# A change to a kernel

A Trainium2 kernel in raw Bass for eight cores. Each change is traced through the code before it is run; then its result is given, and at the end why.

## The inputs

From the reference program:

~~~python
kernel_name = 'mk_hybrid_d1_jaxref_r8_d0d799'
~~~

The reference program's inputs, by name, type and shape, before any split over the cores:

~~~text
L0_attn_a_x: float32 [4, 512, 256]
L0_attn_a_Wq_sem: float32 [128, 256]
L0_attn_a_Wk_sem: float32 [128, 256]
L0_attn_a_Wq_geo: float32 [128, 256]
L0_attn_a_Wk_geo: float32 [128, 256]
L0_attn_a_Wv: float32 [256, 256]
L0_attn_a_Wo: float32 [256, 256]
L0_attn_b_Wqg: float32 [256, 3072]
L0_attn_b_Wkv: float32 [256, 3072]
L0_attn_b_Wo: float32 [2048, 256]
L0_attn_b_ls_iaw: float32 [16]
L0_attn_b_ls_hws: float32 [16]
L0_ffn_w1: float32 [704, 256]
L0_ffn_w2: float32 [704, 256]
L0_ffn_w3: float32 [256, 704]
~~~

## The kernel

This version passes the check below. Parts that the changes do not touch are left out, as marked.

~~~python
from contextlib import ExitStack
import concourse.bass as bass
from concourse import mybir
F32 = mybir.dt.float32
F32R = mybir.dt.float32r
BF16 = mybir.dt.bfloat16
ALU = mybir.AluOpType
ACT = mybir.ActivationFunctionType
AX = mybir.AxisListType
P = 128
B, S, DM = 4, 512, 256
NCORES = 8
HALVES = NCORES // B
OWN = S // HALVES
TB, TO = S // P, OWN // P
KD = DM // P
H = 16
DH = 16
NG, GH = 4, 4
HALF = DH // 2
MROWS = 2
KROWS = 3 * DH
MASKED = -1e30
DK, DV = 64, 128
NPAIR = H // 2
PW = 2 * (DK + 2 * DV)
KC, VC, GC = 0, 2 * DK, 2 * DK + 2 * DV
QW = 2 * 2 * DK
FF = 704
NF = -(-FF // P)
FP = NF * P
LN_EPS, Q_EPS, NORM_EPS = 1e-5, 1e-8, 1e-12
def program(nc, x, consts, own, wqk, wv, wo_a, w12, w3, wb, wq, ls, out):
    ctx = ExitStack()
    with ctx:
        def sb(name, shape, dt=F32):
            return ctx.enter_context(nc.sbuf_tensor(name, shape, dt))
        def sem(name):
            return ctx.enter_context(nc.semaphore(name))
        xres = sb("xres", [P, TB, DM])
        xT_hi = sb("xT_hi", [P, KD, S], F32R)
        xT_lo = sb("xT_lo", [P, KD, S], F32R)
        big_hi = sb("big_hi", [P, 1536], F32R)
        big_lo = sb("big_lo", [P, 1536], F32R)
        wv_hi = sb("wv_hi", [P, KD, DM], F32R)
        wv_lo = sb("wv_lo", [P, KD, DM], F32R)
        woa_hi = sb("woa_hi", [P, KD, DM], F32R)
# ... lines 48 to 51 left out
        ones = sb("ones", [P, P])[:, :]
# ... lines 53 to 69 left out
        asum = sb("asum", [P, 3])
        total = sb("total", [P, 3])
# ... lines 72 to 77 left out
        def sa(name, shape, dt=F32):
            return region.enter_context(nc.sbuf_tensor(name, shape, dt))
        ffn_raw = sa("ffn_raw", [P, 3 * KD * FP])
        w12_raw = ffn_raw[:, 0:2 * KD * FP].rearrange("p (w k f) -> p w k f", w=2, k=KD)
# ... lines 82 to 84 left out
        U = sa("U", [P, 2 * GH * 1280])
        PT = U[:, :].rearrange("p (b g c) -> p b g c", b=2, g=GH)
        wqk_raw, wv_raw, woa_raw = U[:, 0:1536], U[:, 1536:2048], U[:, 2048:2560]
        trig = U[:, 2560:3584].rearrange("p (i t) -> p i t", i=2)
        rot = U[:, 3584:5632].rearrange("p (q y t) -> p q y t", q=2, y=2)
        parts = U[:, 5632:9728].rearrange("p (q a y t) -> p q a y t", q=2, a=2, y=2)
        vg = sa("vg", [P, TB, H, 2 * DH])
        OTs = sa("OTs", [P, 2, S])
        att = sa("att", [P, TB, DM])
        qs = sa("qs", [P, NG, GH, S], F32R)
        ks = sa("ks", [P, NG, GH, S], F32R)
# ... lines 96 to 136 left out
        psum = ctx.enter_context(nc.psum_tensor("psum", [P, 8 * 512], F32))
        bank = [psum[:, i * 512:(i + 1) * 512] for i in range(8)]
        x_in = [sem(f"x_in{h}") for h in range(2)]
        (ident_in, mask_in, ones_in, trig_in, wv_in, woa_in, ls_in, y_out) = (sem(n) for n in (
            "ident_in", "mask_in", "ones_in", "trig_in", "wv_in", "woa_in", "ls_in", "y_out"))
        wqk_in = [sem(f"wqk_in{k}") for k in range(KD)]
        ffn_in = [sem(f"ffn_in{w}") for w in range(3)]
        (half_set, warm_set, mask_zero, bf_const, qs_zero, wq_hi, wq_lo0, wq_lo1, wa_hi, wa_lo) = (sem(n) for n in (
            "half_set", "warm_set", "mask_zero", "bf_const", "qs_zero", "wq_hi", "wq_lo0", "wq_lo1", "wa_hi", "wa_lo"))
        (as_done, as_tot, tot_out, thr_set, below_set, wq_set) = (sem(n) for n in (
            "as_done", "as_tot", "tot_out", "thr_set", "below_set", "wq_set"))
        (ln_stats, ln_mv, ln_eps, ln_rstd, ln_xn, ln_tp, ln_hi, ln_lo) = (sem(n) for n in (
            "ln_stats", "ln_mv", "ln_eps", "ln_rstd", "ln_xn", "ln_tp", "ln_hi", "ln_lo"))
        (pj_mm, pj_t, pj_rot, pj_hi, pj_lo, v_mm, v_out, vg_pad, ks_ones) = (sem(n) for n in (
            "pj_mm", "pj_t", "pj_rot", "pj_hi", "pj_lo", "v_mm", "v_out", "vg_pad", "ks_ones"))
        stack_in = [sem(f"stack_in{g}") for g in range(NG)]
        (p1_mm, p1_red, m_split, m_tr, m_copied) = (sem(n) for n in (
            "p1_mm", "p1_red", "m_split", "m_tr", "m_copied"))
# ... lines 155 to 174 left out
        (nsq_set, npow_set, norm_set, weight_set, tanh_set, factor_set, x_b) = (sem(n) for n in (
            "nsq_set", "npow_set", "norm_set", "weight_set", "tanh_set", "factor_set", "x_b"))
        block = ctx.enter_context(nc.Block())
        P1_BANKS = [(0, (3,)), (1, (0, 2)), (6, (1,))]
        P2_BANKS = [(2, (0,)), (3, (1, 3)), (4, (2,))]
        P2_AT = [0, 512, 1024, 896]
        OT_BANK, TR_BANK = 5, 7
        V_BANKS, OUT_BANKS = [0, 1], [2, 3]
        PJ_BANKS = ((2, 3, 4), (5, 6, 7))
        STEPS = NG * GH
        LAG = 6
        STACKED = 12 * 16
        def split_view(w, k, q):
            return w[:, k * 768 + q * 384:k * 768 + (q + 1) * 384].rearrange("p (y s c) -> p y s c", y=3, s=2)
        def wqk_of(k, q):
            return wqk_raw[:, k * 768:(k + 1) * 768].rearrange("p (s y q c) -> p q y s c", s=2, y=3, q=2)[:, q]
        DOWN_BANKS = [4, 7]
        V_AT, XB, YB, ZB = 0, 2, 3, 4
        SIM_BANKS = [5, 6]
        def out_bank(n):
            return ZB if n < H - 1 else XB
        AGG_BANKS = [7, 5]
        KSS_BANK, KSS_AT = 5, OWN
        NSS_BANK, NSS_AT = 7, OWN
        LN_TILES = (TB, TB, TB, TO)
        LN_BEFORE = (0, TB, 2 * TB, 3 * TB, 3 * TB + TO)
        OWN_BANK = 7
        LN_BANKS = ((0, 1), (5, 6), (5, 6), (5, 6))
        FFN_TOK = (S, OWN)
        def ln_rows(u):
            return xres if u < 3 else res
        def ln_out(u):
            return (xT_hi, xT_lo) if u < 3 else (xo_hi, xo_lo)
        def ln_half(u, h):
            n = LN_TILES[u] // 2
            return range(n * h, n * (h + 1)), slice(n * P * h, n * P * (h + 1)), LN_BEFORE[u] + n * (h + 1)
        def wcols(w, k, c, n):
            return w[:, k * PW + c:k * PW + c + n]
        def stack_rows(eng, g, s):
            q, at = g // 2, 64 * s + 32 * (g % 2)
            slots = ((0, 2), (1,)) if s == 0 else ((0, 1), (2,))
            for a in range(2):
                for y in (1, 0):
                    if a == 0:
                        eng.wait_ge(pj_hi, 2 * q + (1 if y else 2))
                    else:
                        eng.wait_ge(pj_lo, 2 * q + (1 if y else 2))
                    for slot in slots[a]:
                        row = slot * DH + y * HALF
                        eng.dma_start((qs, ks)[s][row:row + HALF, g, :, :].rearrange("p h t -> p (h t)").bitcast(F32),
                                      parts[at:at + 32, q, a, y]).then_inc(stack_in[g], 16)
        @block.sync
        def _(sp):
            for h in range(2):
                tiles = ln_half(0, h)[0]
                sp.dma_start(xres[:, tiles.start:tiles.stop, :],
                             x.rearrange("(t p) c -> p t c", p=P)[:, tiles.start:tiles.stop, :]).then_inc(x_in[h], 16)
            sp.dma_start(ident, consts[:, 0:P]).then_inc(ident_in, 16)
            for k in range(KD):
                sp.dma_start(wqk_raw[:, k * 768:(k + 1) * 768], wqk[k * P:(k + 1) * P, :]).then_inc(wqk_in[k], 16)
            sp.dma_start(trig, consts[:, 3 * P:3 * P + 2 * S].rearrange("p (i c) -> p i c", i=2)).then_inc(trig_in, 16)
            sp.dma_start(ones, consts[:, 2 * P:3 * P]).then_inc(ones_in, 16)
            sp.dma_start(wv_raw.rearrange("p (k c) -> p k c", k=KD),
                         wv.rearrange("(k p) c -> p k c", p=P)).then_inc(wv_in, 16)
            sp.wait_ge(mask_zero, 1)
            sp.dma_start(maskrow[:, S - P:S], consts[:, P:2 * P]).then_inc(mask_in, 16)
            sp.dma_start(woa_raw.rearrange("p (k c) -> p k c", k=KD),
                         wo_a.rearrange("(k p) c -> p k c", p=P)).then_inc(woa_in, 16)
            sp.wait_ge(ks_ones, 2)
            sp.wait_ge(qs_zero, 2)
            sp.dma_start(w12_raw[:, 0], w12[0].rearrange("(k p) f -> p k f", p=P)).then_inc(ffn_in[0], 16)
            stack_rows(sp, 0, 0)
            stack_rows(sp, 1, 0)
            stack_rows(sp, 1, 1)
            for g in (2, 3):
                stack_rows(sp, g, 0)
                stack_rows(sp, g, 1)
            sp.dma_start(w12_raw[:, 1], w12[1].rearrange("(k p) f -> p k f", p=P)).then_inc(ffn_in[1], 16)
            sp.dma_start(w3_raw, w3.rearrange("(f p) c -> p f c", p=P)).then_inc(ffn_in[2], 16)
            sp.dma_start(ls_sb[:, :, :], ls).then_inc(ls_in, 16)
            sp.dma_start(own_sb[:, :], own).then_inc(ls_in, 16)
            sp.dma_start(headsum[:, :], consts[:, 3 * P + 2 * S:3 * P + 2 * S + 2]).then_inc(ls_in, 16)
            sp.wait_ge(wq_set, 3)
            for p in range(NPAIR):
                if p >= 2:
                    sp.wait_ge(w_hi_set, 2 * (p - 1))
                    sp.wait_ge(w_lo_set, 4 * (p - 1))
                sp.dma_start(w_raw[p % 2][:, :], wb[p]).then_inc(wb_in[p % 2], 16)
                if p % 2 == 0:
                    if p:
                        sp.wait_ge(qw_hi_set, p // 2)
                        sp.wait_ge(qw_lo_set, p // 2)
                    sp.dma_start(qw_raw[:, :], wq[p // 2]).then_inc(qw_in, 16)
            for t in range(TO):
                sp.wait_ge(x_f, 2 + t + 1)
                sp.dma_start(out[t * P:(t + 1) * P, :], res[:, t, :]).then_inc(y_out, 16)
            sp.wait_ge(y_out, TO * 16)
        @block.gpsimd
        def _(pool):
            pool.memset(expo[:, 0:8], -0.5).then_inc(half_set, 1)
            pool.memset(expo[:, 8:16], -0.25).then_inc(half_set, 1)
            pool.memset(eps[:, :], LN_EPS).then_inc(half_set, 1)
            pool.memset(maskrow[:, 0:S - P], 0.0).then_inc(mask_zero, 1)
            pool.memset(vg[:, :, :, :], 0.0).then_inc(vg_pad, 1)
            pool.wait_ge(vg_pad, 1)
            pool.memset(vg[:, :, :, DH:DH + 1], 1.0).then_inc(vg_pad, 1)
            pool.memset(ks[:, 2:NG, :, :].bitcast(F32), 1.0).then_inc(ks_ones, 1)
            pool.wait_ge(half_set, 3)
            def ln_rstd_of(u):
                for h in range(2):
                    tiles, _, done = ln_half(u, h)
                    at = slice(tiles.start, tiles.stop)
                    pool.wait_ge(ln_mv, done)
                    pool.tensor_tensor(varied[:, at], mv[:, at, 1], eps[:, at], ALU.add).then_inc(ln_eps, 1)
                    pool.wait_ge(ln_eps, 2 * u + h + 1)
                    pool.tensor_tensor(rstd[:, at], varied[:, at], expo[:, at], ALU.pow).then_inc(ln_rstd, 1)
            ln_rstd_of(0)
            for k in range(KD):
                pool.wait_ge(wq_hi, KD + k + 1)
                pool.tensor_tensor(split_view(big_lo, k, 1), wqk_of(k, 1), split_view(big_hi, k, 1).bitcast(F32),
                                   ALU.subtract).then_inc(wq_lo1, 1)
            pool.wait_ge(wa_hi, 1)
            pool.tensor_tensor(wv_lo[:, :, :].rearrange("p k c -> p (k c)"), wv_raw,
                               wv_hi[:, :, :].rearrange("p k c -> p (k c)").bitcast(F32), ALU.subtract).then_inc(wa_lo, 1)
            pool.wait_ge(wa_hi, 2)
            pool.tensor_tensor(woa_lo[:, :, :].rearrange("p k c -> p (k c)"), woa_raw,
                               woa_hi[:, :, :].rearrange("p k c -> p (k c)").bitcast(F32), ALU.subtract).then_inc(wa_lo, 1)
            def thresholds():
                pool.wait_ge(tot_out, 1)
                pool.tensor_scalar(thr[:, 0, :], total[:, :], 1.0 / (FF * DM), Q_EPS, ALU.mult, ALU.add).then_inc(thr_set, 1)
                pool.wait_ge(thr_set, 1)
                pool.tensor_scalar(thr[:, 1, :], thr[:, 0, :], 0.5, None, ALU.mult).then_inc(thr_set, 1)
                pool.tensor_scalar(thr[:, 2, :], thr[:, 0, :], -0.5, None, ALU.mult).then_inc(thr_set, 1)
                pool.wait_ge(thr_set, 3)
            def below(w):
                pool.tensor_scalar(quantized[w], raw[w], thr[:, 2, w:w + 1], None, ALU.is_lt).then_inc(below_set, 1)
# ... lines 311 to 345 left out
            def query_norms(p):
                pool.wait_ge(qmax_set, p + 1)
                pool.tensor_tensor(qinv[:, :], qss[:, :], expo[:, 0:4], ALU.pow).then_inc(qpow_set, 1)
# ... lines 349 to 353 left out
            def value_norms(p):
                pool.wait_ge(vmax_set, p + 1)
                pool.tensor_tensor(kvinv[:, 8:16], kvss[:, 8:16], expo[:, 8:16], ALU.pow).then_inc(vpow_set, 1)
# ... lines 357 to 393 left out
        def _(act):
            act.preload_act_table(ACT.Exp)
            act.wait_ge(warm_set, 2)
            for i in range(2):
                act.activation(qs[:, 2 * i:2 * i + 2].rearrange("p k h t -> p (k h t)"), zero[:, :].broadcast_to([P, 2 * GH * S]),
                               ACT.Copy).then_inc(qs_zero, 1)
            for q in range(2):
                for k in range(KD):
                    if q == 0:
                        act.wait_ge(wqk_in[k], 16)
                    act.activation(split_view(big_hi, k, q), wqk_of(k, q), ACT.Copy).then_inc(wq_hi, 1)
            def ln_high(u):
                for h in range(2):
                    tokens = ln_half(u, h)[1]
                    n = tokens.stop - tokens.start
                    act.wait_ge(ln_tp, 2 * u + h + 1)
                    act.activation(ln_out(u)[0][:, :, tokens], bank[LN_BANKS[u][h]][:, 0:KD * n].rearrange("p (k t) -> p k t", k=KD),
                                   ACT.Copy).then_inc(ln_hi, 1)
            ln_high(0)
            act.wait_ge(mask_in, 16)
            act.activation(ident_b[:, :], ident, ACT.Copy).then_inc(bf_const, 1)
            act.activation(mask_b[:, :], maskrow[:, S - P:S], ACT.Copy).then_inc(bf_const, 1)
            act.wait_ge(wv_in, 16)
            act.activation(wv_hi[:, :, :].rearrange("p k c -> p (k c)"), wv_raw, ACT.Copy).then_inc(wa_hi, 1)
            def sum_weights(w):
                act.wait_ge(ffn_in[w], 16)
                act.activation(quantized[w], raw[w], ACT.Abs, accum_out=asum[:, w:w + 1]).then_inc(as_done, 1)
            def parts_high(q):
                act.wait_ge(pj_rot, q + 1)
                act.activation(parts[:, q, 0, 1].bitcast(F32R), rot[:, q, 1], ACT.Copy).then_inc(pj_hi, 1)
                act.wait_ge(pj_mm, 3 * q + 3)
                act.activation(parts[:, q, 0, 0].bitcast(F32R), bank[PJ_BANKS[q][2]], ACT.Copy).then_inc(pj_hi, 1)
            parts_high(0)
            stack_rows(act, 0, 1)
            parts_high(1)
            act.wait_ge(vg_pad, 2)
            for i in range(2):
                act.wait_ge(v_mm, i + 1)
                act.activation(vg[:, 2 * i:2 * i + 2, :, 0:DH], bank[V_BANKS[i]].rearrange("p (t h d) -> p t h d", t=2, d=DH),
                               ACT.Copy).then_inc(v_out, 1)
            act.wait_ge(woa_in, 16)
            act.activation(woa_hi[:, :, :].rearrange("p k c -> p (k c)"), woa_raw, ACT.Copy).then_inc(wa_hi, 1)
            sum_weights(0)
            def max_out(k):
                act.wait_ge(m_tr, k + 1)
                if k >= 1:
                    act.wait_ge(m_in[k - 1], 16)
                act.activation(mT[:, :], bank[TR_BANK][0:MROWS * GH * TB, 0:P], ACT.Copy).then_inc(m_copied, 1)
                act.wait_ge(m_copied, k + 1)
                act.wait_ge(p1_red, 12 * (k + 1))
                act.dma_start(qs[KROWS:KROWS + MROWS, k, :, :].rearrange("p h t -> p (h t)").bitcast(F32), mT[:, :]).then_inc(m_in[k], 16)
            def exps(u):
                k, g = divmod(u, GH)
                for j in range(3):
                    act.wait_ge(p2_mm, 3 * u + j + 1)
                    if g == 0 and j == 0:
                        if k >= 2:
                            act.wait_ge(pv_mm, k - 1)
                        elif k == 1:
                            for q in range(NG):
                                act.wait_ge(stack_in[q], STACKED)
                        else:
                            act.wait_ge(wa_lo, 2)
                            act.wait_ge(wq_lo1, KD)
                            act.wait_ge(pj_lo, 4)
                    n = (512, 512, 256)[j]
                    act.activation(PT[:, k % 2, g, 512 * j:512 * j + n], bank[2 + j][:, 0:n], ACT.Exp,
                                   scale=float(DH) ** -0.5).then_inc(p2_exp, 1)
            def ot_out(k):
                act.wait_ge(pv_mm, k + 1)
                if k >= 2:
                    act.wait_ge(ot_tr, k - 1)
                act.activation(OTs[:, k % 2], bank[OT_BANK], ACT.Copy).then_inc(ot_copied, 1)
            def attended_high(c):
                act.wait_ge(at_tr, c + 1)
                act.activation(xT_hi[:, c, :], bank[TR_BANK], ACT.Copy).then_inc(at_hi, 1)
            max_out(0)
            for u in range(STEPS):
                exps(u)
                if u % 4 == 2 and u // 4 + 1 < NG:
                    max_out(u // 4 + 1)
                if u in (8, 9):
                    sum_weights(u - 7)
                if u == 12:
                    act.wait_ge(as_tot, 1)
                    act.activation(total[:, :], bank[0][:, 0:3], ACT.Copy).then_inc(tot_out, 1)
                if u % 4 == 2 and u >= 6:
                    ot_out((u - 6) // 4)
                if u == 13:
                    attended_high(0)
            ot_out(NG - 1)
            attended_high(1)
            act.wait_ge(ls_in, 3 * 16)
            act.activation(head[:, 0, :], ls_sb[:, 0, :], ACT.Exp).then_inc(ls_exp, 1)
            act.activation(head[:, 3, :], ls_sb[:, 1, :], ACT.Exp).then_inc(ls_exp, 1)
            act.preload_act_table(ACT.Sigmoid)
            def ffn_act(v):
                n_tok = FFN_TOK[v]
                ln_high(2 * v + 1)
                def high(f):
                    n = NF * v + f
                    act.wait_ge(hid_set, n + 1)
                    if f >= 3:
                        act.wait_ge(dn_mm, (NF - 1) * v + f - 2)
                    act.activation(big_hi[:, (f % 3) * S:(f % 3) * S + n_tok], hid[:, f % 2, 0:n_tok], ACT.Copy).then_inc(hi_set, 1)
                for f in range(NF):
                    n = NF * v + f
# ... lines 501 to 563 left out
            def norm_tanh(p):
                act.wait_ge(norm_set, p + 1)
                act.activation(norm[:, 1], norm[:, 0], ACT.Tanh).then_inc(tanh_set, 1)
# ... lines 567 to 604 left out
        def _(dve):
            def ln_stat(u, h):
                tiles, _, done = ln_half(u, h)
                for t in tiles:
                    dve.bn_stats(stats[:, t, :], ln_rows(u)[:, t, :]).then_inc(ln_stats, 1)
                dve.wait_ge(ln_stats, done)
                for t in tiles:
                    dve.bn_aggr(mv[:, t, :], stats[:, t, :]).then_inc(ln_mv, 1)
            def ln_norm(u):
                for h in range(2):
                    tiles = ln_half(u, h)[0]
                    dve.wait_ge(ln_rstd, 2 * u + h + 1)
                    if u >= 1:
                        dve.wait_ge(ln_tp, 2 * u)
                    for t in tiles:
                        dve.tensor_scalar(xn[:, t, :], ln_rows(u)[:, t, :], mv[:, t, 0:1], rstd[:, t:t + 1],
                                          ALU.subtract, ALU.mult).then_inc(ln_xn, 1)
            def ln_low(u):
                hi, lo = ln_out(u)
                for h in range(2):
                    tokens = ln_half(u, h)[1]
                    n = tokens.stop - tokens.start
                    dve.wait_ge(ln_hi, 2 * u + h + 1)
                    dve.tensor_tensor(lo[:, :, tokens], bank[LN_BANKS[u][h]][:, 0:KD * n].rearrange("p (k t) -> p k t", k=KD),
                                      hi[:, :, tokens].bitcast(F32), ALU.subtract).then_inc(ln_lo, 1)
            dve.memset(xT_lo[:, 0, :].bitcast(F32), 0.0).then_inc(warm_set, 1)
            dve.memset(zero[:, :], 0.0).then_inc(warm_set, 1)
            dve.memset(ks[:, 0:2, :, :].bitcast(F32), 1.0).then_inc(ks_ones, 1)
            for h in range(2):
                dve.wait_ge(x_in[h], 16)
                ln_stat(0, h)
            ln_norm(0)
            for k in range(KD):
                dve.wait_ge(wq_hi, k + 1)
                dve.tensor_tensor(split_view(big_lo, k, 0), wqk_of(k, 0), split_view(big_hi, k, 0).bitcast(F32),
                                  ALU.subtract).then_inc(wq_lo0, 1)
            ln_low(0)
            dve.wait_ge(trig_in, 16)
            for q in range(2):
                geo, swapped, plain = (bank[i] for i in PJ_BANKS[q])
                dve.wait_ge(pj_mm, 3 * q + 1)
                dve.tensor_tensor(rot[:, q, 0], geo, trig[:, 0], ALU.mult).then_inc(pj_t, 1)
                dve.wait_ge(pj_mm, 3 * q + 2)
                dve.tensor_tensor(rot[:, q, 1], swapped, trig[:, 1], ALU.mult).then_inc(pj_t, 1)
                dve.wait_ge(pj_t, 2 * q + 2)
                dve.tensor_tensor(rot[:, q, 1], rot[:, q, 1], rot[:, q, 0], ALU.add).then_inc(pj_rot, 1)
                dve.wait_ge(pj_hi, 2 * q + 1)
                dve.tensor_tensor(parts[:, q, 1, 1].bitcast(F32R), rot[:, q, 1], parts[:, q, 0, 1], ALU.subtract).then_inc(pj_lo, 1)
                dve.wait_ge(pj_hi, 2 * q + 2)
                dve.tensor_tensor(parts[:, q, 1, 0].bitcast(F32R), plain, parts[:, q, 0, 0], ALU.subtract).then_inc(pj_lo, 1)
            def ternary(w):
                dve.wait_ge(below_set, w + 1)
                dve.scalar_tensor_tensor(quantized[w], raw[w], thr[:, 1, w:w + 1], quantized[w].bitcast(F32),
                                         ALU.is_gt, ALU.subtract).then_inc(wq_set, 1)
            def row_max(n):
                g = n % GH
                for j, (to, its) in enumerate(P1_BANKS):
# ... lines 662 to 664 left out
                    if 3 * n + j >= 2:
                        dve.wait_ge(p1_red, 3 * n + j - 1)
                    c = 0
                    for it in its:
# ... lines 669 to 673 left out
            def split_max(k):
                n = GH * TB
                dve.wait_ge(p1_red, 12 * (k + 1))
                if k >= 1:
                    dve.wait_ge(m_tr, k)
                dve.tensor_scalar(m2[:, 0:n], mx[:, :], -1.0, None, ALU.mult).then_inc(m_split, 1)
                dve.wait_ge(m_split, 2 * k + 1)
                dve.scalar_tensor_tensor(m2[:, n:2 * n], mx[:, :], -1.0, m2[:, 0:n].bitcast(F32), ALU.mult, ALU.subtract).then_inc(m_split, 1)
            def normalise(k):
                ot = bank[TR_BANK].rearrange("p (t g c) -> p t g c", t=TB, g=GH)
                dve.wait_ge(ot_tr, k + 1)
                if k >= 1:
                    dve.wait_ge(att_set, k)
                dve.reciprocal(rden[:, :, :], ot[:, :, :, DH:DH + 1].rearrange("p t g o -> p t (g o)")).then_inc(den_inv, 1)
                dve.wait_ge(den_inv, k + 1)
                dve.tensor_tensor(att[:, :, k * GH * DH:(k + 1) * GH * DH].rearrange("p t (g d) -> p t g d", g=GH), ot[:, :, :, 0:DH],
                                  rden[:, :, :].rearrange("p t (g o) -> p t g o", o=1).broadcast_to([P, TB, GH, DH]),
                                  ALU.mult).then_inc(att_set, 1)
            def attended_low(c):
                dve.wait_ge(at_hi, c + 1)
                dve.tensor_tensor(xT_lo[:, c, :], bank[TR_BANK], xT_hi[:, c, :].bitcast(F32), ALU.subtract).then_inc(at_lo, 1)
            dve.wait_ge(mask_in, 16)
            for n in range(STEPS):
                row_max(n)
                if n % GH == GH - 1:
                    split_max(n // GH)
                if n == 14:
                    normalise(0)
            normalise(1)
            ternary(0)
            attended_low(0)
            ternary(1)
            normalise(2)
            ternary(2)
            normalise(3)
            attended_low(1)
            for r in range(2):
                dve.wait_ge(oa_mm, r + 1)
                rows = xres[:, 2 * r:2 * r + 2, :]
                dve.tensor_tensor(rows, bank[OUT_BANKS[r]].rearrange("p (t c) -> p t c", t=2), rows, ALU.add).then_inc(x_a, 1)
                dve.wait_ge(x_a, r + 1)
                ln_stat(1, r)
            ln_norm(1)
            ln_low(1)
            dve.wait_ge(ls_exp, 2)
            dve.tensor_scalar(head[:, 0, :], head[:, 0, :], 1.0, None, ALU.add).then_inc(r_set, 1)
            dve.wait_ge(r_set, 1)
            dve.reciprocal(head[:, 1, :], head[:, 0, :]).then_inc(r_set, 1)
# ... lines 722 to 919 left out
        def _(pe):
            def ln_transpose(u):
                for h in range(2):
                    tiles, _, done = ln_half(u, h)
                    pe.wait_ge(ln_xn, done)
                    for k in range(KD):
                        for i, t in enumerate(tiles):
                            c = (k * len(tiles) + i) * P
                            last = pe.transpose(bank[LN_BANKS[u][h]][:, c:c + P], xn[:, t, k * P:(k + 1) * P], ident)
                    last.then_inc(ln_tp, 1)
            def split_product(to, left, right):
                for i, (a, b) in enumerate(((0, 0), (0, 1), (1, 0))):
                    for k in range(KD):
                        last = pe.matmul(to, left(k)[a], right(k)[b], start=(i == 0 and k == 0), stop=(i == 2 and k == KD - 1))
                return last
            pe.wait_ge(warm_set, 1)
            for _ in range(16):
                pe.matmul(bank[TR_BANK], xT_lo[:, 0, 0:P], xT_lo[:, 0, :], start=True, stop=True)
            def keep_warm(n, to):
                for _ in range(n):
                    pe.matmul(bank[to], woa_hi[:, 0, 0:P], woa_hi[:, :, :].rearrange("p k c -> p (k c)"), start=True, stop=True)
            pe.wait_ge(ident_in, 16)
            ln_transpose(0)
            def project_parts(q):
                for m, y in enumerate((1, 2, 0)):
                    to = bank[PJ_BANKS[q][m]]
                    for i, (w, xt) in enumerate(((big_hi, xT_hi), (big_hi, xT_lo), (big_lo, xT_hi))):
                        if q == 0 and m == 0:
                            pe.wait_ge((ln_hi, ln_lo, wq_lo0)[i], 2)
                        if q == 1 and m == 0 and i == 2:
                            pe.wait_ge(wq_lo1, KD)
                        for k in range(KD):
                            if m == 0 and i == 0:
                                pe.wait_ge(wq_hi, KD * q + k + 1)
                            c = k * 768 + q * 384 + y * P
                            last = pe.matmul(to, w[:, c:c + P], xt[:, k, :], start=(i == 0 and k == 0), stop=(i == 2 and k == KD - 1))
                    last.then_inc(pj_mm, 1)
            project_parts(0)
            project_parts(1)
            pe.wait_ge(wa_lo, 1)
            for t in range(TB):
                last = split_product(bank[V_BANKS[t // 2]][:, (t % 2) * DM:(t % 2 + 1) * DM],
# ... lines 962 to 965 left out
            def scores1(n):
                k, g = divmod(n, GH)
                if g == 0:
                    pe.wait_ge(stack_in[k], STACKED)
                if n == 0:
                    pe.wait_ge(v_out, 2)
                    pe.wait_ge(pj_t, 4)
                for j, (to, its) in enumerate(P1_BANKS):
                    if n:
                        pe.wait_ge(p1_red, 3 * n + j - 2)
                    to, c = bank[to], 0
                    for it in its:
# ... lines 978 to 981 left out
            def scores2(u):
                k, g = divmod(u, GH)
                if g == 0:
                    pe.wait_ge(m_in[k], 16)
                    if k == 0:
                        pe.wait_ge(bf_const, 2)
                for j, (to, jts) in enumerate(P2_BANKS):
                    if u:
                        pe.wait_ge(p2_exp, 3 * u + j - 2)
                    to, c = bank[to], 0
# ... lines 992 to 998 left out
                    pe.matmul(diagonals, mask_b[:, :], ident_b[:, :] if n == 1 else ident_b[:, :].rearrange(
                        "p (o c) -> p o c", o=1).broadcast_to([P, 2, P]), start=False, stop=True,
                              skip_group_check=True).then_inc(p2_mm, 1)
            def values(k, i):
                pe.wait_ge(p2_exp, 3 * GH * (k + 1))
                if i == 0 and k >= 1:
                    pe.wait_ge(ot_copied, k)
                for jt in (2 * i, 2 * i + 1):
                    w = S - jt * P
                    for g in range(GH):
                        last = pe.matmul(bank[OT_BANK][2 * DH * g:2 * DH * (g + 1), jt * P:S], vg[:, jt, GH * k + g, :],
                                         PT[:, k % 2, g, P2_AT[jt]:P2_AT[jt] + w], start=(jt == 0), stop=(jt == TB - 1),
                                         skip_group_check=True)
                if i:
                    last.then_inc(pv_mm, 1)
            def transpose_max(k):
                pe.wait_ge(m_split, 2 * k + 2)
                if k >= 1:
                    pe.wait_ge(m_copied, k)
                if k == NG - 1:
                    pe.wait_ge(att_set, 1)
                pe.transpose(bank[TR_BANK][0:MROWS * GH * TB, 0:P], m2[:, :].bitcast(F32), ident).then_inc(m_tr, 1)
            def transpose_values(k):
                pe.wait_ge(ot_copied, k + 1)
                pe.wait_ge(m_copied, min(NG, NG - 1 + k))
                if k >= 1:
                    pe.wait_ge(att_set, k)
                if k >= 2:
                    pe.wait_ge(at_lo, k // 2)
                for t in range(TB):
                    last = pe.transpose(bank[TR_BANK][:, t * P:(t + 1) * P], OTs[:, k % 2, t * P:(t + 1) * P], ident)
                last.then_inc(ot_tr, 1)
            def transpose_attended(c):
                pe.wait_ge(att_set, 2 * c + 2)
                for t in range(TB):
                    last = pe.transpose(bank[TR_BANK][:, t * P:(t + 1) * P], att[:, t, c * P:(c + 1) * P], ident)
                last.then_inc(at_tr, 1)
            for n in range(STEPS + LAG + 2):
# ... lines 1037 to 1045 left out
                    values((n - 11) // GH, 1)
                if n >= 13 and n % GH == 1:
                    transpose_values((n - 13) // GH)
                if n == 18:
                    pe.wait_ge(as_done, 3)
                    pe.wait_ge(p1_red, 3 * STEPS)
                    pe.matmul(bank[0][:, 0:3], ones, asum[:, :], start=True, stop=True).then_inc(as_tot, 1)
                    transpose_attended(0)
            def attention_out(c, r):
                pe.wait_ge(at_lo, c + 1)
                for t in (2 * r, 2 * r + 1):
                    for i, (x_t, w) in enumerate(((xT_hi, woa_hi), (xT_hi, woa_lo), (xT_lo, woa_hi))):
                        last = pe.matmul(bank[OUT_BANKS[r]][:, (t % 2) * DM:(t % 2 + 1) * DM], x_t[:, c, t * P:(t + 1) * P], w[:, c, :],
                                         start=(c == 0 and t % 2 == 0 and i == 0), stop=(c == KD - 1 and i == 2), skip_group_check=True)
                if c == KD - 1:
                    last.then_inc(oa_mm, 1)
# ... lines 1062 to 1120 left out
            def weights(p, c, n):
                return lambda k: (wcols(w_hi[p % 2], k, c, n), wcols(w_lo[p % 2], k, c, n))
            def batch_tokens(k):
                return xT_hi[:, k, :], xT_lo[:, k, :]
            def own_tokens(k):
                return xo_hi[:, k, :], xo_lo[:, k, :]
# ... lines 1127 to 1272 left out
    plain, swapped = heads * HALF + d, heads * HALF + (d + HALF // 2) % HALF
# ... lines 1274 to 1280 left out
    consts = np.concatenate([np.eye(P), np.where(i[None, :] > i[:, None], MASKED, 0.0), np.ones((P, P)),
                             np.cos(angle), np.sin(angle) * sign, of_head], axis=1)
# ... lines 1283 to 1289 left out
    w12 = np.zeros((2, DM, FP), np.float32)
# ... lines 1291 to 1299 left out
def kernel(**inputs):
# ... lines 1301 to 1305 left out
    args = {k: nc.dram_tensor("in_" + k, v.shape, mybir.dt.from_np(v.dtype), kind="ExternalInput").ap() for k, v in cores[0].items()}
    out = nc.dram_tensor("out_x", (OWN, DM), F32, kind="ExternalOutput").ap()
# ... lines 1308 to 1311 left out
~~~

## The check

Each version is built for the chip and then run in the instruction-level simulator with its race detector on. The run must end, and the outputs must be finite and agree with the reference within bounds. A version can fail by a data race, a semaphore race, a deadlock, NaN or inf, wrong values, a read of memory that it has not written, or a refusal by the build. The simulator fills memory that was never written with NaN and refuses most reads of bytes that still belong to an earlier tile. The race detector takes semaphore waits and drains, with what follows from them, as order. Queue order serves between TensorE's matmuls and transposes, except in the row-tile case below; on another engine it does not order a compute instruction's write after an earlier compute instruction's read, whatever the distance. It also counts as data races, when nothing orders them, two engines on one PSUM bank and 32-partition quadrant, reads included; two matmuls from different row tiles of one tiling mode into one bank and quadrant; and two Pool instructions in which different Q7 cores both read or both write the same 16 partitions, the cores being counted from each operand's start partition. A wait on an engine's compute instruction covers its earlier compute instructions. Most reads of SBUF or PSUM bytes last written under another tensor's name are refused, padding included.

## Change 1, to the kernel above

~~~diff
--- before.py
+++ after.py
@@ -40,8 +40,8 @@
         xres = sb("xres", [P, TB, DM])
         xT_hi = sb("xT_hi", [P, KD, S], F32R)
         xT_lo = sb("xT_lo", [P, KD, S], F32R)
-        big_hi = sb("big_hi", [P, 1536], F32R)
-        big_lo = sb("big_lo", [P, 1536], F32R)
+        big_hi = sb("big_hi", [P, 2048], F32R)
+        big_lo = sb("big_lo", [P, 2048], F32R)
         wv_hi = sb("wv_hi", [P, KD, DM], F32R)
         wv_lo = sb("wv_lo", [P, KD, DM], F32R)
         woa_hi = sb("woa_hi", [P, KD, DM], F32R)
@@ -86,8 +86,8 @@
         PT = U[:, :].rearrange("p (b g c) -> p b g c", b=2, g=GH)
         wqk_raw, wv_raw, woa_raw = U[:, 0:1536], U[:, 1536:2048], U[:, 2048:2560]
         trig = U[:, 2560:3584].rearrange("p (i t) -> p i t", i=2)
-        rot = U[:, 3584:5632].rearrange("p (q y t) -> p q y t", q=2, y=2)
-        parts = U[:, 5632:9728].rearrange("p (q a y t) -> p q a y t", q=2, a=2, y=2)
+        rot = U[:, 3584:5632].rearrange("p (u y t) -> p u y t", u=2, y=2)
+        parts = U[:, 5632:9728].rearrange("p (g a t) -> p g a t", g=NG, a=2)
         vg = sa("vg", [P, TB, H, 2 * DH])
         OTs = sa("OTs", [P, 2, S])
         att = sa("att", [P, TB, DM])
@@ -141,8 +141,10 @@
             "ident_in", "mask_in", "ones_in", "trig_in", "wv_in", "woa_in", "ls_in", "y_out"))
         wqk_in = [sem(f"wqk_in{k}") for k in range(KD)]
         ffn_in = [sem(f"ffn_in{w}") for w in range(3)]
-        (half_set, warm_set, mask_zero, bf_const, qs_zero, wq_hi, wq_lo0, wq_lo1, wa_hi, wa_lo) = (sem(n) for n in (
-            "half_set", "warm_set", "mask_zero", "bf_const", "qs_zero", "wq_hi", "wq_lo0", "wq_lo1", "wa_hi", "wa_lo"))
+        (half_set, warm_set, mask_zero, bf_const, qs_zero, trig_one, wq_zero, wa_hi, wa_lo) = (sem(n) for n in (
+            "half_set", "warm_set", "mask_zero", "bf_const", "qs_zero", "trig_one", "wq_zero", "wa_hi", "wa_lo"))
+        wq_hi = [sem(f"wq_hi{k}") for k in range(KD)]
+        wq_lo = [sem(f"wq_lo{k}") for k in range(KD)]
         (as_done, as_tot, tot_out, thr_set, below_set, wq_set) = (sem(n) for n in (
             "as_done", "as_tot", "tot_out", "thr_set", "below_set", "wq_set"))
         (ln_stats, ln_mv, ln_eps, ln_rstd, ln_xn, ln_tp, ln_hi, ln_lo) = (sem(n) for n in (
@@ -175,19 +177,22 @@
         (nsq_set, npow_set, norm_set, weight_set, tanh_set, factor_set, x_b) = (sem(n) for n in (
             "nsq_set", "npow_set", "norm_set", "weight_set", "tanh_set", "factor_set", "x_b"))
         block = ctx.enter_context(nc.Block())
-        P1_BANKS = [(0, (3,)), (1, (0, 2)), (6, (1,))]
-        P2_BANKS = [(2, (0,)), (3, (1, 3)), (4, (2,))]
+        P1_BANKS = [(4, (3,)), (5, (0, 2)), (6, (1,))]
+        P2_BANKS = [(0, (0,)), (1, (1, 3)), (2, (2,))]
         P2_AT = [0, 512, 1024, 896]
-        OT_BANK, TR_BANK = 5, 7
-        V_BANKS, OUT_BANKS = [0, 1], [2, 3]
-        PJ_BANKS = ((2, 3, 4), (5, 6, 7))
+        OT_BANK, TR_BANK = 3, 7
+        V_BANKS, OUT_BANKS = [2, 3], [4, 5]
+        PJ_BANKS = ((2, 3), (4, 5), (6, 7), (0, 1))
         STEPS = NG * GH
         LAG = 6
-        STACKED = 12 * 16
-        def split_view(w, k, q):
-            return w[:, k * 768 + q * 384:k * 768 + (q + 1) * 384].rearrange("p (y s c) -> p y s c", y=3, s=2)
-        def wqk_of(k, q):
-            return wqk_raw[:, k * 768:(k + 1) * 768].rearrange("p (s y q c) -> p q y s c", s=2, y=3, q=2)[:, q]
+        STACKED = 6 * 16
+        PLAIN, SWAPPED = 0, 1
+        def of_groups(w, k, kind, y):
+            tiles = w[:, k * 1024:(k + 1) * 1024].rearrange("p (g i s y c) -> p g i s y c", g=NG, i=2, s=2, y=2)
+            return tiles[:, :, kind, :, y, :]
+        def wqk_of(k, m):
+            return wqk_raw[:, k * 768:(k + 1) * 768].rearrange("p (s m g c) -> p m g s c", s=2, m=3, g=NG)[:, m]
+        WQK = ((PLAIN, 0, 0), (PLAIN, 1, 1), (SWAPPED, 1, 2))
         DOWN_BANKS = [4, 7]
         V_AT, XB, YB, ZB = 0, 2, 3, 4
         SIM_BANKS = [5, 6]
@@ -211,18 +216,12 @@
         def wcols(w, k, c, n):
             return w[:, k * PW + c:k * PW + c + n]
         def stack_rows(eng, g, s):
-            q, at = g // 2, 64 * s + 32 * (g % 2)
             slots = ((0, 2), (1,)) if s == 0 else ((0, 1), (2,))
             for a in range(2):
-                for y in (1, 0):
-                    if a == 0:
-                        eng.wait_ge(pj_hi, 2 * q + (1 if y else 2))
-                    else:
-                        eng.wait_ge(pj_lo, 2 * q + (1 if y else 2))
-                    for slot in slots[a]:
-                        row = slot * DH + y * HALF
-                        eng.dma_start((qs, ks)[s][row:row + HALF, g, :, :].rearrange("p h t -> p (h t)").bitcast(F32),
-                                      parts[at:at + 32, q, a, y]).then_inc(stack_in[g], 16)
+                eng.wait_ge((pj_hi, pj_lo)[a], g + 1)
+                for slot in slots[a]:
+                    eng.dma_start((qs, ks)[s][slot * DH:(slot + 1) * DH, g, :, :].rearrange("p h t -> p (h t)").bitcast(F32),
+                                  parts[64 * s:64 * (s + 1), g, a]).then_inc(stack_in[g], 16)
         @block.sync
         def _(sp):
             for h in range(2):
@@ -232,7 +231,9 @@
             sp.dma_start(ident, consts[:, 0:P]).then_inc(ident_in, 16)
             for k in range(KD):
                 sp.dma_start(wqk_raw[:, k * 768:(k + 1) * 768], wqk[k * P:(k + 1) * P, :]).then_inc(wqk_in[k], 16)
-            sp.dma_start(trig, consts[:, 3 * P:3 * P + 2 * S].rearrange("p (i c) -> p i c", i=2)).then_inc(trig_in, 16)
+            sp.wait_ge(trig_one, 1)
+            for r in (32, 96):
+                sp.dma_start(trig[r:r + 32], consts[r:r + 32, 3 * P:3 * P + 2 * S].rearrange("p (i c) -> p i c", i=2)).then_inc(trig_in, 16)
             sp.dma_start(ones, consts[:, 2 * P:3 * P]).then_inc(ones_in, 16)
             sp.dma_start(wv_raw.rearrange("p (k c) -> p k c", k=KD),
                          wv.rearrange("(k p) c -> p k c", p=P)).then_inc(wv_in, 16)
@@ -243,13 +244,9 @@
             sp.wait_ge(ks_ones, 2)
             sp.wait_ge(qs_zero, 2)
             sp.dma_start(w12_raw[:, 0], w12[0].rearrange("(k p) f -> p k f", p=P)).then_inc(ffn_in[0], 16)
-            stack_rows(sp, 0, 0)
-            stack_rows(sp, 1, 0)
-            stack_rows(sp, 1, 1)
-            for g in (2, 3):
+            sp.dma_start(w12_raw[:, 1], w12[1].rearrange("(k p) f -> p k f", p=P)).then_inc(ffn_in[1], 16)
+            for g in range(NG):
                 stack_rows(sp, g, 0)
-                stack_rows(sp, g, 1)
-            sp.dma_start(w12_raw[:, 1], w12[1].rearrange("(k p) f -> p k f", p=P)).then_inc(ffn_in[1], 16)
             sp.dma_start(w3_raw, w3.rearrange("(f p) c -> p f c", p=P)).then_inc(ffn_in[2], 16)
             sp.dma_start(ls_sb[:, :, :], ls).then_inc(ls_in, 16)
             sp.dma_start(own_sb[:, :], own).then_inc(ls_in, 16)
@@ -274,7 +271,11 @@
             pool.memset(expo[:, 0:8], -0.5).then_inc(half_set, 1)
             pool.memset(expo[:, 8:16], -0.25).then_inc(half_set, 1)
             pool.memset(eps[:, :], LN_EPS).then_inc(half_set, 1)
+            pool.memset(trig, 1.0).then_inc(trig_one, 1)
             pool.memset(maskrow[:, 0:S - P], 0.0).then_inc(mask_zero, 1)
+            for k in range(KD):
+                pool.memset(of_groups(big_hi, k, SWAPPED, 0).bitcast(F32), 0.0).then_inc(wq_zero, 1)
+                pool.memset(of_groups(big_lo, k, SWAPPED, 0).bitcast(F32), 0.0).then_inc(wq_zero, 1)
             pool.memset(vg[:, :, :, :], 0.0).then_inc(vg_pad, 1)
             pool.wait_ge(vg_pad, 1)
             pool.memset(vg[:, :, :, DH:DH + 1], 1.0).then_inc(vg_pad, 1)
@@ -289,10 +290,10 @@
                     pool.wait_ge(ln_eps, 2 * u + h + 1)
                     pool.tensor_tensor(rstd[:, at], varied[:, at], expo[:, at], ALU.pow).then_inc(ln_rstd, 1)
             ln_rstd_of(0)
-            for k in range(KD):
-                pool.wait_ge(wq_hi, KD + k + 1)
-                pool.tensor_tensor(split_view(big_lo, k, 1), wqk_of(k, 1), split_view(big_hi, k, 1).bitcast(F32),
-                                   ALU.subtract).then_inc(wq_lo1, 1)
+            for i, (kind, y, m) in enumerate(WQK):
+                pool.wait_ge(wq_hi[0], i + 1)
+                pool.tensor_tensor(of_groups(big_lo, 0, kind, y), wqk_of(0, m), of_groups(big_hi, 0, kind, y).bitcast(F32),
+                                   ALU.subtract).then_inc(wq_lo[0], 1)
             pool.wait_ge(wa_hi, 1)
             pool.tensor_tensor(wv_lo[:, :, :].rearrange("p k c -> p (k c)"), wv_raw,
                                wv_hi[:, :, :].rearrange("p k c -> p (k c)").bitcast(F32), ALU.subtract).then_inc(wa_lo, 1)
@@ -397,11 +398,9 @@
             for i in range(2):
                 act.activation(qs[:, 2 * i:2 * i + 2].rearrange("p k h t -> p (k h t)"), zero[:, :].broadcast_to([P, 2 * GH * S]),
                                ACT.Copy).then_inc(qs_zero, 1)
-            for q in range(2):
-                for k in range(KD):
-                    if q == 0:
-                        act.wait_ge(wqk_in[k], 16)
-                    act.activation(split_view(big_hi, k, q), wqk_of(k, q), ACT.Copy).then_inc(wq_hi, 1)
+            act.wait_ge(wqk_in[0], 16)
+            for kind, y, m in WQK:
+                act.activation(of_groups(big_hi, 0, kind, y), wqk_of(0, m), ACT.Copy).then_inc(wq_hi[0], 1)
             def ln_high(u):
                 for h in range(2):
                     tokens = ln_half(u, h)[1]
@@ -418,14 +417,10 @@
             def sum_weights(w):
                 act.wait_ge(ffn_in[w], 16)
                 act.activation(quantized[w], raw[w], ACT.Abs, accum_out=asum[:, w:w + 1]).then_inc(as_done, 1)
-            def parts_high(q):
-                act.wait_ge(pj_rot, q + 1)
-                act.activation(parts[:, q, 0, 1].bitcast(F32R), rot[:, q, 1], ACT.Copy).then_inc(pj_hi, 1)
-                act.wait_ge(pj_mm, 3 * q + 3)
-                act.activation(parts[:, q, 0, 0].bitcast(F32R), bank[PJ_BANKS[q][2]], ACT.Copy).then_inc(pj_hi, 1)
-            parts_high(0)
-            stack_rows(act, 0, 1)
-            parts_high(1)
+            for g in range(NG):
+                act.wait_ge(pj_rot, g + 1)
+                act.activation(parts[:, g, 0].bitcast(F32R), rot[:, g % 2, 1], ACT.Copy).then_inc(pj_hi, 1)
+                stack_rows(act, g, 1)
             act.wait_ge(vg_pad, 2)
             for i in range(2):
                 act.wait_ge(v_mm, i + 1)
@@ -433,7 +428,8 @@
                                ACT.Copy).then_inc(v_out, 1)
             act.wait_ge(woa_in, 16)
             act.activation(woa_hi[:, :, :].rearrange("p k c -> p (k c)"), woa_raw, ACT.Copy).then_inc(wa_hi, 1)
-            sum_weights(0)
+            for w in range(3):
+                sum_weights(w)
             def max_out(k):
                 act.wait_ge(m_tr, k + 1)
                 if k >= 1:
@@ -454,10 +450,11 @@
                                 act.wait_ge(stack_in[q], STACKED)
                         else:
                             act.wait_ge(wa_lo, 2)
-                            act.wait_ge(wq_lo1, KD)
+                            act.wait_ge(wq_lo[0], 3)
+                            act.wait_ge(wq_lo[1], 3)
                             act.wait_ge(pj_lo, 4)
                     n = (512, 512, 256)[j]
-                    act.activation(PT[:, k % 2, g, 512 * j:512 * j + n], bank[2 + j][:, 0:n], ACT.Exp,
+                    act.activation(PT[:, k % 2, g, 512 * j:512 * j + n], bank[P2_BANKS[j][0]][:, 0:n], ACT.Exp,
                                    scale=float(DH) ** -0.5).then_inc(p2_exp, 1)
             def ot_out(k):
                 act.wait_ge(pv_mm, k + 1)
@@ -472,14 +469,12 @@
                 exps(u)
                 if u % 4 == 2 and u // 4 + 1 < NG:
                     max_out(u // 4 + 1)
-                if u in (8, 9):
-                    sum_weights(u - 7)
-                if u == 12:
+                if u == 1:
                     act.wait_ge(as_tot, 1)
-                    act.activation(total[:, :], bank[0][:, 0:3], ACT.Copy).then_inc(tot_out, 1)
+                    act.activation(total[:, :], bank[TR_BANK][:, 2 * P:2 * P + 3], ACT.Copy).then_inc(tot_out, 1)
                 if u % 4 == 2 and u >= 6:
                     ot_out((u - 6) // 4)
-                if u == 13:
+                if u == 14:
                     attended_high(0)
             ot_out(NG - 1)
             attended_high(1)
@@ -634,24 +629,25 @@
                 dve.wait_ge(x_in[h], 16)
                 ln_stat(0, h)
             ln_norm(0)
-            for k in range(KD):
-                dve.wait_ge(wq_hi, k + 1)
-                dve.tensor_tensor(split_view(big_lo, k, 0), wqk_of(k, 0), split_view(big_hi, k, 0).bitcast(F32),
-                                  ALU.subtract).then_inc(wq_lo0, 1)
+            dve.wait_ge(wqk_in[1], 16)
+            for kind, y, m in WQK:
+                dve.tensor_copy(of_groups(big_hi, 1, kind, y), wqk_of(1, m)).then_inc(wq_hi[1], 1)
             ln_low(0)
-            dve.wait_ge(trig_in, 16)
-            for q in range(2):
-                geo, swapped, plain = (bank[i] for i in PJ_BANKS[q])
-                dve.wait_ge(pj_mm, 3 * q + 1)
-                dve.tensor_tensor(rot[:, q, 0], geo, trig[:, 0], ALU.mult).then_inc(pj_t, 1)
-                dve.wait_ge(pj_mm, 3 * q + 2)
-                dve.tensor_tensor(rot[:, q, 1], swapped, trig[:, 1], ALU.mult).then_inc(pj_t, 1)
-                dve.wait_ge(pj_t, 2 * q + 2)
-                dve.tensor_tensor(rot[:, q, 1], rot[:, q, 1], rot[:, q, 0], ALU.add).then_inc(pj_rot, 1)
-                dve.wait_ge(pj_hi, 2 * q + 1)
-                dve.tensor_tensor(parts[:, q, 1, 1].bitcast(F32R), rot[:, q, 1], parts[:, q, 0, 1], ALU.subtract).then_inc(pj_lo, 1)
-                dve.wait_ge(pj_hi, 2 * q + 2)
-                dve.tensor_tensor(parts[:, q, 1, 0].bitcast(F32R), plain, parts[:, q, 0, 0], ALU.subtract).then_inc(pj_lo, 1)
+            for i, (kind, y, m) in enumerate(WQK):
+                dve.wait_ge(wq_hi[1], i + 1)
+                dve.tensor_tensor(of_groups(big_lo, 1, kind, y), wqk_of(1, m), of_groups(big_hi, 1, kind, y).bitcast(F32),
+                                  ALU.subtract).then_inc(wq_lo[1], 1)
+            dve.wait_ge(trig_in, 2 * 16)
+            for g in range(NG):
+                plain, swapped = (bank[i] for i in PJ_BANKS[g])
+                dve.wait_ge(pj_mm, 2 * g + 1)
+                dve.tensor_tensor(rot[:, g % 2, 0], plain, trig[:, 0], ALU.mult).then_inc(pj_t, 1)
+                dve.wait_ge(pj_mm, 2 * g + 2)
+                dve.tensor_tensor(rot[:, g % 2, 1], swapped, trig[:, 1], ALU.mult).then_inc(pj_t, 1)
+                dve.wait_ge(pj_t, 2 * g + 2)
+                dve.tensor_tensor(rot[:, g % 2, 1], rot[:, g % 2, 1], rot[:, g % 2, 0], ALU.add).then_inc(pj_rot, 1)
+                dve.wait_ge(pj_hi, g + 1)
+                dve.tensor_tensor(parts[:, g, 1].bitcast(F32R), rot[:, g % 2, 1], parts[:, g, 0], ALU.subtract).then_inc(pj_lo, 1)
             def ternary(w):
                 dve.wait_ge(below_set, w + 1)
                 dve.scalar_tensor_tensor(quantized[w], raw[w], thr[:, 1, w:w + 1], quantized[w].bitcast(F32),
@@ -699,12 +695,12 @@
                     split_max(n // GH)
                 if n == 14:
                     normalise(0)
+            ternary(0)
             normalise(1)
-            ternary(0)
             attended_low(0)
             ternary(1)
+            ternary(2)
             normalise(2)
-            ternary(2)
             normalise(3)
             attended_low(1)
             for r in range(2):
@@ -940,22 +936,35 @@
                     pe.matmul(bank[to], woa_hi[:, 0, 0:P], woa_hi[:, :, :].rearrange("p k c -> p (k c)"), start=True, stop=True)
             pe.wait_ge(ident_in, 16)
             ln_transpose(0)
-            def project_parts(q):
-                for m, y in enumerate((1, 2, 0)):
-                    to = bank[PJ_BANKS[q][m]]
-                    for i, (w, xt) in enumerate(((big_hi, xT_hi), (big_hi, xT_lo), (big_lo, xT_hi))):
-                        if q == 0 and m == 0:
-                            pe.wait_ge((ln_hi, ln_lo, wq_lo0)[i], 2)
-                        if q == 1 and m == 0 and i == 2:
-                            pe.wait_ge(wq_lo1, KD)
+            def project_parts(g):
+                def tile(kind, products):
+                    to = bank[PJ_BANKS[g][kind]]
+                    for i in products:
+                        w, xt = ((big_hi, xT_hi), (big_hi, xT_lo), (big_lo, xT_hi))[i]
                         for k in range(KD):
-                            if m == 0 and i == 0:
-                                pe.wait_ge(wq_hi, KD * q + k + 1)
-                            c = k * 768 + q * 384 + y * P
+                            c = k * 1024 + g * 256 + kind * P
                             last = pe.matmul(to, w[:, c:c + P], xt[:, k, :], start=(i == 0 and k == 0), stop=(i == 2 and k == KD - 1))
-                    last.then_inc(pj_mm, 1)
-            project_parts(0)
-            project_parts(1)
+                    return last
+                if g == 0:
+                    pe.wait_ge(wq_zero, 2 * KD)
+                    pe.wait_ge(ln_hi, 2)
+                    for k in range(KD):
+                        pe.wait_ge(wq_hi[k], 3)
+                    tile(PLAIN, (0,))
+                    tile(SWAPPED, (0,))
+                    pe.wait_ge(ln_lo, 2)
+                    tile(PLAIN, (1,))
+                    tile(SWAPPED, (1,))
+                    for k in range(KD):
+                        pe.wait_ge(wq_lo[k], 3)
+                    tile(PLAIN, (2,)).then_inc(pj_mm, 1)
+                    tile(SWAPPED, (2,)).then_inc(pj_mm, 1)
+                else:
+                    tile(PLAIN, (0, 1, 2)).then_inc(pj_mm, 1)
+                    tile(SWAPPED, (0, 1, 2)).then_inc(pj_mm, 1)
+            for g in range(NG):
+                project_parts(g)
+            pe.wait_ge(pj_t, 2)
             pe.wait_ge(wa_lo, 1)
             for t in range(TB):
                 last = split_product(bank[V_BANKS[t // 2]][:, (t % 2) * DM:(t % 2 + 1) * DM],
@@ -968,8 +977,7 @@
                 if g == 0:
                     pe.wait_ge(stack_in[k], STACKED)
                 if n == 0:
-                    pe.wait_ge(v_out, 2)
-                    pe.wait_ge(pj_t, 4)
+                    pe.wait_ge(pj_t, 6)
                 for j, (to, its) in enumerate(P1_BANKS):
                     if n:
                         pe.wait_ge(p1_red, 3 * n + j - 2)
@@ -985,6 +993,8 @@
                     pe.wait_ge(m_in[k], 16)
                     if k == 0:
                         pe.wait_ge(bf_const, 2)
+                        pe.wait_ge(v_out, 2)
+                        pe.wait_ge(pj_t, 2 * NG)
                 for j, (to, jts) in enumerate(P2_BANKS):
                     if u:
                         pe.wait_ge(p2_exp, 3 * u + j - 2)
@@ -1015,6 +1025,7 @@
                 pe.wait_ge(m_split, 2 * k + 2)
                 if k >= 1:
                     pe.wait_ge(m_copied, k)
+                    pe.wait_ge(tot_out, 1)
                 if k == NG - 1:
                     pe.wait_ge(att_set, 1)
                 pe.transpose(bank[TR_BANK][0:MROWS * GH * TB, 0:P], m2[:, :].bitcast(F32), ident).then_inc(m_tr, 1)
@@ -1046,10 +1057,11 @@
                     values((n - 11) // GH, 1)
                 if n >= 13 and n % GH == 1:
                     transpose_values((n - 13) // GH)
-                if n == 18:
+                if n == 7:
+                    pe.wait_ge(m_copied, 1)
                     pe.wait_ge(as_done, 3)
-                    pe.wait_ge(p1_red, 3 * STEPS)
-                    pe.matmul(bank[0][:, 0:3], ones, asum[:, :], start=True, stop=True).then_inc(as_tot, 1)
+                    pe.matmul(bank[TR_BANK][:, 2 * P:2 * P + 3], ones, asum[:, :], start=True, stop=True).then_inc(as_tot, 1)
+                if n == 19:
                     transpose_attended(0)
             def attention_out(c, r):
                 pe.wait_ge(at_lo, c + 1)
~~~

### Trace

1. The diff in order.
- `big_hi`/`big_lo` go from 1536 to 2048 columns. The `parts` view is re-cut inside `U`; `rot` only has an axis renamed.
- `wq_hi`, `wq_lo` become lists. `trig_one`, `wq_zero` are new.
- P1 banks are 4,5,6; P2 0,1,2; OT 3; V 2,3; OUT 4,5; PJ is four pairs. `STACKED` is 96.
- `of_groups` and `WQK` are new; `wqk_of` is redefined. `stack_rows` issues 3 DMAs per side.
- SP: `trig` loads rows 32..63 and 96..127; `w12[1]` moves earlier; SP stacks only s=0.
- Pool: memsets of `trig` and of the swapped y=0 columns; low parts for k=0 only.
- ACT: high parts for k=0; ACT stacks s=1; all `sum_weights` come before `max_out(0)`; total is read at u==1 from bank 7; `attended_high(0)` moves to u==14.
- DVE: k=1 high and low; a four-group rotation loop; the ternaries move.
- PE: `project_parts(g)`, new waits, totals at n==7, `transpose_attended(0)` at n==19.

2. Space. The big tensors grow by 2 x 512 x 4 = 4096 bytes per partition. Most other allocations are left out, so the total cannot be formed. This stays a risk.

3. Weight layout. Old raw columns are (s,y,q,c) = 2x3x2x64; the new reading is (s,m,g,c) = 2x3x4x32, the same bytes with q and c's top bit forming g. `of_groups` puts an element at k·1024+g·256+kind·128+s·64+y·32+c, and PE reads `c = k * 1024 + g * 256 + kind * P`, 128 wide. For k=1, g=3, SWAPPED the columns are 1920..2047, in bounds. Both views are [P,4,2,32].
Is any column unwritten? WQK fills PLAIN y=0, PLAIN y=1 and SWAPPED y=1; the four Pool memsets fill SWAPPED y=0 of hi and lo for both k, and `pe.wait_ge(wq_zero, 2 * KD)` is 4. Complete.

4. Rotation arithmetic. Output row is 64s+32y+c. For y=0, `trig` is 1.0 in both planes and swapped is 0, so the sum is the plain value. For y=1 it is geo·cos + swapped·sin. Old trig rows 32..63 and 96..127 served odd groups while rows 0..31 and 64..95 served even ones. Do even groups need other angles? The host's angle lines are left out; c = 4d+h by the stacking, and a rotation angle by d alone would fit both.
SP waits `trig_one` before both DMAs, and DVE waits `trig_in` 32, which carries the memset's order too.

5. Stacking. Source is 64 rows x 512 in order (y,d,h); destination is 16 rows x 2048, row y·8+d, free (h,t). The element order is equal. s=0 gives slots 0,2 then 1; s=1 gives 0,1 then 2: six DMAs, 96. Only the full 96 is waited for.
ACT now writes `ks` groups 2 and 3, which Pool memsets. Is that ordered, as ACT has no `ks_ones` wait? Pool issues the memset before `ln_rstd_of(0)`; DVE waits `ln_rstd`, and ACT waits `pj_rot` from DVE. A wait on Pool's later instruction covers the memset, so this is ordered.

6. g=2 writes `rot[:,0,0]`; its last reader, g=0's add, finished before `pj_hi` 1. g=2's swapped product, then its add, overwrite `rot[:,0,1]`, read by ACT for g=0 (`pj_hi` 1 was waited for) and by DVE's subtract for g=0. DVE's own queue order does not suffice for that subtract, but at g=1 DVE waits `pj_t` 4, whose instructions follow it. The line `dve.wait_ge(pj_t, 2 * g + 2)` settles it; g=3 likewise through `pj_t` 6.

7. High and low parts. DVE waits `wqk_in[1]`, copies into F32R, then waits `wq_hi[1]` 1,2,3 before each subtract. Pool does k=0 behind `wq_hi[0]`. Each semaphore has one incrementing engine. The copy has an F32R output, as other DVE outputs here do; low is formed from the stored high, so the sum is restored.

8. Projection banks. LN uses 0,1; g=0 uses 2,3 and waits `ln_hi` 2, `ln_lo` 2, so g=3's writes into 0,1 follow those readers. g=0's two open groups lie in different banks, so neither start flag clears the other's bits, which the Trainium skill's PSUM page limits to one bank. V reuses 2,3 after `pj_t` 2. P1 (4,5,6) and TR 7 follow `pj_t` 6. P2 (0,1,2) follows `pj_t` 8 and `v_out` 2; OT 3 comes after scores2. No conflict.

9. `PT` overlay. k=0 writes U[0:5120], over raw weights, trig and most of rot. ACT waits `wa_lo` 2, both `wq_lo` at 3 and `pj_lo` 4; ACT's own reads of wqk, woa and rot precede those through `wq_hi`, `wa_hi` and `pj_hi`. k=1 writes from 5120 after all four `stack_in` reach 96. Covered.

10. Totals. ACT sums three weights before `max_out(0)`. `ffn_in[2]` comes after SP's stacking, which needs only `pj_hi`/`pj_lo` 4, incremented before the sums. PE at n==7 waits `m_copied` 1 (ACT's reading of bank 7) and `as_done` 3, then writes columns 256..258. ACT after exps(1) waits `as_tot`; scores2(1) would be at n=7 by LAG 6, so there is no circle there. `transpose_max(1)` waits `tot_out`. Can it be issued before the n==7 block? It needs row maxima through n=7 and its result is needed by scores2(4) at n=10; its call line is left out, and a slot at n=8 or 9 gives no circle.
Who waits `ones_in`? No printed line does, in either version; whether a left-out line does is not seen, so earliness at n==7 stays open.

11. Later bank 7. n==17 transposes values 1. DVE runs ternary(0), which needs only Pool's `below_set` 1 behind `tot_out`, then normalise(1). At n==19 PE waits `att_set` 2. ACT at u==14 (scores2(14) at n=20) copies OT 2, then attended high. At n=21 PE waits `ot_copied` 3 and `at_lo` 1, both reachable. `transpose_values(0)` waits `m_copied` 3, from ACT u==6, n=12. No cycle.

12. OUT banks 4,5. `attention_out` waits `at_lo`, which DVE increments after every row_max, so old P1 reads are finished. DVE adds banks 4,5 into `xres`, then norms; `ln_transpose(1)` into bank 5 waits `ln_xn`, later on DVE. The removed `p1_red` wait guarded bank 0, no longer a P1 bank. Hidden `keep_warm` calls name unseen banks and cannot be tested.

13. `quantized` 1 and 2 are now written earlier; their storage is left out. `ffn_raw` is a tensor of its own, so the earlier `w12[1]` load meets no printed reader.

14. Weighing. No printed line gives a fault. The riskiest new access is the reuse of bank 7 for totals, closed by `pe.wait_ge(m_copied, 1)` before it and `pe.wait_ge(tot_out, 1)` after. Remaining doubts are the unseen space total, the `ones_in` wait and `keep_warm` banks. The forecast is that the version passes.

Verdict before the run: it passes the check (chance of passing: 76 in 100).

### Result

The version passed the check. It also gave the right result on a Trainium2 chip.

## Why change 1 passed

A near version failed with a data race:

~~~text
PsumBankConflict: PSUM bank conflict (core 0): Activation READ(psum) and the earlier PE WRITE(psum) both use PSUM bank 7, partitions 0-31, and nothing orders them: the earlier instruction is PE instruction #156 and engine Activation is only synchronized with PE instructions through #155.
Prior Instruction I-2368 :  PE Matmult wait:S[as_done]>=3 out=[dt.float32@psum_set+3840:[[4096, 128], [1, 3]]] in=[dt.float32@asum_set:[[3, 128], [1, 3]], dt.float32@ones_set:[[128, 128], [1, 128]]] start_tensor_calc=True stop_tensor_calc=True tile_size=(128, 128) tile_position=(0, 0)  update:S[as_tot]++1
[cut]
~~~

From that version to this one:

~~~diff
--- before.py
+++ after.py
@@ -470,5 +470,5 @@
                 if u % 4 == 2 and u // 4 + 1 < NG:
                     max_out(u // 4 + 1)
-                if u == 2:
+                if u == 1:
                     act.wait_ge(as_tot, 1)
                     act.activation(total[:, :], bank[TR_BANK][:, 2 * P:2 * P + 3], ACT.Copy).then_inc(tot_out, 1)
@@ -1026,4 +1026,5 @@
                 if k >= 1:
                     pe.wait_ge(m_copied, k)
+                    pe.wait_ge(tot_out, 1)
                 if k == NG - 1:
                     pe.wait_ge(att_set, 1)
@@ -1032,5 +1033,4 @@
                 pe.wait_ge(ot_copied, k + 1)
                 pe.wait_ge(m_copied, min(NG, NG - 1 + k))
-                pe.wait_ge(tot_out, 1)
                 if k >= 1:
                     pe.wait_ge(att_set, k)
@@ -1058,5 +1058,6 @@
                 if n >= 13 and n % GH == 1:
                     transpose_values((n - 13) // GH)
-                if n == 8:
+                if n == 7:
+                    pe.wait_ge(m_copied, 1)
                     pe.wait_ge(as_done, 3)
                     pe.matmul(bank[TR_BANK][:, 2 * P:2 * P + 3], ones, asum[:, :], start=True, stop=True).then_inc(as_tot, 1)
~~~

The easiest place to break was bank 7. It now holds the totals matmul as well as the `max_out` transposes, in different columns. The Trainium skill's PSUM page and the check's rule both forbid unordered access by two engines to one bank and quadrant, whatever the columns.

This version makes a chain. PE waits `m_copied` 1, so `max_out(0)` has finished reading. It then writes the totals at `n == 7`. ACT reads them after `exps(1)` and increments `tot_out`. `transpose_max(1)` waits `pe.wait_ge(tot_out, 1)`, and `max_out(1)` waits that transpose's `m_tr`. Every hand-over between the two engines is therefore waited for.

The near version wrote the totals at `n == 8`, had no `tot_out` wait in `transpose_max`, and read the totals at `u == 2`, after `max_out(1)`. The message names the `as_done` matmul, #156, and an ACT read synchronized only through #155. The message does not name the read, but the code leaves only `max_out(1)`'s copy, which reads partitions 0 to 31 of bank 7. The total's own read waits `as_tot`, and every later ACT read of bank 7 follows that wait. `max_out(0)` precedes the exps that PE has waited for by `n == 8`. Likely #155 is `transpose_max(1)`; its call line is left out.

The move to `u == 1` is needed too. With the new `tot_out` wait, a read left behind `max_out(1)` would close a circle: `max_out(1)` waits `m_tr` 2, which would wait for `tot_out` (not run).

The trace in hindsight. The forecast was right. Step 10 decided it, and step 14 names both closing waits, `m_copied` before the totals matmul and `tot_out` after it. Step 10 did not spell out that the total must be read before `max_out(1)`, although it places that read after `exps(1)`.

Step 10 rested on the left-out PE loop lines for the place of `transpose_max(1)` and of `scores2(1)`. Step 4 rested on the left-out angle lines, and steps 2, 12 and 13 left the space total, `keep_warm` and the storage of `quantized` open. The pass settles these for the check: the kernel fits, the even-group angles agree with the reference, and no unordered access was reported for `ones`, for the `keep_warm` banks or for the earlier quantizing. The right result on the chip is reported separately.

To carry over. When a result is moved into a PSUM bank that another engine already reads, list every access to that bank in order and find a wait at each hand-over between engines, even for disjoint columns. Then check that the reader's new place on its own queue comes before any wait that depends on it.
